# A change to a kernel

A Trainium2 kernel in raw Bass. Each change is traced through the code before it is run; then its result is given, and at the end why.

## The inputs

The reference program's inputs, by name, type and shape:

~~~text
L0_attn_x: float32 [2, 2048, 512]
L0_attn_Wq: float32 [512, 2048]
L0_attn_Wk: float32 [512, 2048]
L0_attn_Wv: float32 [512, 2048]
L0_attn_Wa: float32 [512, 16]
L0_attn_ba: float32 [16]
L0_attn_Wb: float32 [512, 16]
L0_attn_bb: float32 [16]
L0_attn_Wg: float32 [512, 2048]
L0_attn_Wo: float32 [2048, 512]
L0_attn_qcw: float32 [2048, 4]
L0_attn_qcb: float32 [2048]
L0_attn_kcw: float32 [2048, 4]
L0_attn_kcb: float32 [2048]
L0_attn_vcw: float32 [2048, 4]
L0_attn_vcb: float32 [2048]
L0_attn_ln_w: float32 [128]
L0_attn_ln_b: float32 [128]
L0_ffn_topk_idx: int32 [2, 256, 4]
L0_ffn_topk_weight: float32 [2, 256, 4]
L0_ffn_gate_weight: float32 [16, 352, 512]
L0_ffn_up_weight: float32 [16, 352, 512]
L0_ffn_down_weight: float32 [16, 512, 352]
~~~

## The kernel

This version passes the check below. Parts that the changes do not touch are left out, as marked.

~~~python
from contextlib import ExitStack
import concourse.bass as bass
import concourse.mybir as mybir
F32 = mybir.dt.float32
F32R = mybir.dt.float32r
I32 = mybir.dt.int32
ALU = mybir.AluOpType
ACT = mybir.ActivationFunctionType
P = 128
B, T, HID = 2, 2048, 512
H, D = 16, 128
KS = 4
NT = B * T
KC = HID // P
C = 128
G = 4
GT = G * C
GROUPS = T // GT
NG = NT // GT
NH = B * H
E, I, TOPK = 16, 352, 4
# ... lines 22 to 24 left out
SB = 16
TB = 32
NB = P // SB
STEPS = 38
UNROLL = 3
CHAIN = {1: 0, 6: 1, 8: 2, 11: 3, 15: 4, 18: 5, 19: 6, 22: 7, 23: 8, 26: 9, 30: 10, 36: 11}
PIECES = [len(range(-(-48 * i // STEPS), -(-48 * (i + 1) // STEPS))) for i in range(STEPS)]
PJ_OF = [[0, 1, 2, 0], [1, 2, 0, 1], [2, 0, 1, 2], [0, 1, 2, 1]]
# ... lines 33 to 43 left out
PLACE_AT = {30: (0, 1), 7: (2, 3)}
TN_PLACE_AT = 6
# ... lines 46 to 51 stand in the diff
def wait(eng, sem, value):
    if isinstance(value, int) and value <= 0:
        return
    eng.wait_ge(sem, value)
def fixed(eng, value, most):
    return value if isinstance(value, int) else eng.snap(eng.to_reg(value), max_val=most)
def loop(eng, n, turn):
    turn(0)
    with eng.Fori(1, n) as i:
        turn(i)
def program(nc, x, Wq, Wk, Wv, Wab, bab, Wg, Wo, taps, ln_w, ln_b, topk_idx, topk_weight, gate_up, down, out):
# ... lines 63 to 70 stand in the diff
        scale_d = nc.dram_tensor("scale_d", (NG, H, GT), F32, kind="Internal").ap()
        oT_d = nc.dram_tensor("oT_d", (NH, P, T), F32, kind="Internal").ap()
        base_d = nc.dram_tensor("base_d", (P // SB, 2, SB, G * SB), F32, kind="Internal").ap()
        x_rows = x.rearrange("b t n -> (b t) n")
        out_rows = out.rearrange("b t n -> (b t) n")
        ident = sb("ident", [P, 2, P])
        pow_half = sb("pow_half", [P, G])
        moe = sb("moe", [P, GT // P, HID])
        bank = [ctx.enter_context(nc.psum_tensor(f"bank{i}", [P, 512], F32)) for i in range(8)]
        x0 = (sb("x0_hi", [P, KC, GT], F32R), sb("x0_lo", [P, KC, GT], F32R))
# ... lines 81 to 92 stand in the diff
    TT = GT // P
    with ExitStack() as ctx:
        def sb(name, shape, dt=F32):
            return ctx.enter_context(nc.sbuf_tensor(name, shape, dt))
        def sem(name):
            return ctx.enter_context(nc.semaphore(name))
        x_hi, x_lo = x0
        w_hi, w_lo = w_cut
# ... lines 101 to 133 left out
        x_loaded = sem("x_loaded")
# ... lines 135 to 138 left out
        xn_done = sem("xn_done")
# ... lines 140 to 163 left out
        h_done = sem("h_done")
        h_hi_done = sem("h_hi_done")
# ... lines 166 to 171 stand in the diff
        END = E // 2 - 1
        def parts(g):
            return (x_hi, x_lo) if isinstance(g, int) and g == 0 else (xT_hi, xT_lo)
        block = ctx.enter_context(nc.Block())
        @block.sync
        def _(sp):
            def load_x(g):
                sp.dma_start(x_in[:], x_rows[bass.ds(g * GT, GT), :].rearrange("(i p) n -> p i n", p=P))\
                  .then_inc(x_loaded, 16)
            def load_expert(i):
                e = fixed(sp, i & (E - 1), E - 1)
                wait(sp, gu_lo_done, i)
                sp.dma_start(gu_raw[:], gate_up[bass.ds(e, 1)].rearrange("o (k p) n -> p (o k) n", p=P))\
                  .then_inc(gu_loaded, 16)
                wait(sp, dn_lo_done, i)
                sp.dma_start(dn_raw[:, 0:2], down[bass.ds(e, 1), 0:2 * P].rearrange("o (k p) n -> p (o k) n", p=P))\
                  .then_inc(dn_loaded, 16)
                sp.dma_start(dn_raw[0:I - 2 * P, 2], down[bass.ds(e, 1), 2 * P:I].rearrange("o p n -> (o p) n"))\
                  .then_inc(dn_loaded, 16)
            def store(g):
                hi, lo = parts(g)
                wait(sp, hi_done, g * TT + TT)
                sp.dma_start(xT_hi_d[bass.ds(g, 1)].rearrange("o p k t -> (o p) k t"), hi[:].bitcast(F32))\
                  .then_inc(xT_stored, 16)
                wait(sp, ab_done, g + 1)
                wait(sp, lo_done, g * TT + TT)
                sp.dma_start(xT_lo_d[bass.ds(g, 1)].rearrange("o p k t -> (o p) k t"), lo[:].bitcast(F32))\
                  .then_inc(xT_stored, 16)
                for part, dst in enumerate(gates_d[0:2]):
                    sp.dma_start(dst[bass.ds(g, 1)].rearrange("o h t -> (o h) t"), ab[part * H:(part + 1) * H, :])\
                      .then_inc(ab_stored, 16)
                wait(sp, gam_done, (g + 1) * G)
                sp.dma_start(gates_d[2][bass.ds(g, 1)].rearrange("o h t -> (o h) t"), gam[:].rearrange("h c t -> h (c t)"))\
                  .then_inc(ab_stored, 16)
# ... lines 206 to 211 stand in the diff
            wait(sp, dn_cleared, 1)
            load_expert(0)
# ... lines 214 to 224 stand in the diff
                load_expert(2 * j + 2)
                store(j)
            wait(sp, xn_done, END * TT)
            load_expert(2 * END + 1)
            load_x(END)
# ... lines 230 to 235 stand in the diff
            pool.memset(ident[:], 0.0).then_inc(const_built, 1)
            pool.memset(pow_half[:], -0.5).then_inc(const_built, 1)
            wait(pool, const_built, 2)
            for c in range(2):
                pool.affine_select(out=ident[:, c], in_=ident[:, c], compare_op=ALU.not_equal, fill=1.0, base=0,
# ... lines 241 to 243 left out
            def cut_low(e, q):
                wait(pool, dn_hi_done, e + 1)
                pool.tensor_tensor(dn_lo[:, q], dn_raw[:], dn_hi[:, q].bitcast(F32), ALU.subtract)\
                    .then_inc(dn_lo_done, 1)
            def deviation(g):
                wait(pool, veps_done, 2 * g + 2)
                pool.tensor_tensor(rstd[:], veps[:], pow_half[:], ALU.pow).then_inc(rstd_done, 1)
            def low(g, tiles):
                hi, lo = parts(g)
                for i in tiles:
# ... lines 254 to 257 left out
                    pool.tensor_tensor(lo[:, :, cols], xT[:, :, cols], hi[:, :, cols].bitcast(F32),
                                       ALU.subtract).then_inc(lo_done, 1)
# ... lines 260 to 266 stand in the diff
                        n = IC[m][1]
# ... lines 268 to 273 stand in the diff
                        cut_low(e + 1, 1 - q)
                    if group and q == 0:
# ... lines 276 to 283 stand in the diff
                pool.tensor_tensor(w_lo[:, i], w_raw[:, i], w_hi[:, i].bitcast(F32), ALU.subtract).then_inc(w_lo_done, 1)
            turn(END, final=True)
        @block.vector
        def _(dve):
            def statistics(g):
                last = TT - 1
                for i in range(TT):
                    if i == 0:
                        wait(dve, x_loaded, g * 16 + 16)
# ... lines 293 to 335 left out
            def cut_low(e, q):
                wait(dve, gu_hi_done, e + 1)
                dve.tensor_tensor(gu_lo[:, q], gu_raw[:], gu_hi[:, q].bitcast(F32), ALU.subtract)\
                   .then_inc(gu_lo_done, 1)
            cut_low(0, 0)
            gammas(0)
            def turn(j, group=True, final=False):
                for q in range(2):
                    e = 2 * j + q
                    for m in range(NM):
                        n = IC[m][1]
                        wait(dve, gated_done, NM * e + m + 1)
                        wait(dve, h_lo_done, NM * e)
                        dve.tensor_tensor(h[0:n, m], gated[0:n, m % 2], bank[2 * (m % 2) + 1][0:n, :], ALU.mult)\
                           .then_inc(h_done, 1)
                    if not (final and q == 1):
                        cut_low(e + 1, 1 - q)
                    if group and q == 0:
                        statistics(j)
                    if final and q == 1:
                        gammas(j)
                    for t in range(TT):
                        wait(dve, down_done, TT * e + t + 1)
                        wait(dve, moe_done, TT * e + 1)
                        dve.scalar_tensor_tensor(out=moe[:, t], in0=DOWN[t][:], scalar=route[:, t, bass.ds(e, 1)],
                                                 in1=moe[:, t], op0=ALU.mult, op1=ALU.add).then_inc(moe_done, 1)
                    if group and q == 0:
                        normalise(j)
                    if group and q == 1 and not final:
                        gammas(j)
# ... lines 366 to 370 left out
        def _(act):
            def cut_high(e, q):
                wait(act, gu_loaded, 16 * e + 16)
                act.activation(gu_hi[:, q], gu_raw[:], ACT.Copy).then_inc(gu_hi_done, 1)
                wait(act, dn_loaded, 32 * e + 32)
                act.activation(dn_hi[:, q], dn_raw[:], ACT.Copy).then_inc(dn_hi_done, 1)
            def take(g, tiles):
                for i in tiles:
# ... lines 379 to 386 left out
                    act.activation(parts(g)[0][:, :, cols], tile, ACT.Copy).then_inc(hi_done, 1)
            def gates(g):
                wait(act, z_done, g + 1)
                wait(act, ab_stored, g * 64)
                act.activation(ab[:], PREP[0][0:2 * H, :], ACT.Sigmoid, bias=bab_s[:, 0:1]).then_inc(ab_done, 1)
            take(0, range(TT))
# ... lines 393 to 399 stand in the diff
                        n = IC[m][1]
                        wait(act, gu_done, NM * e + m + 1)
                        wait(act, h_done, NM * e + max(m - 1, 0))
                        act.activation(gated[0:n, m % 2], bank[2 * (m % 2)][0:n, :], ACT.Silu).then_inc(gated_done, 1)
# ... lines 404 to 417 stand in the diff
                act.activation(w_hi[:, i], w_raw[:, i], ACT.Copy).then_inc(w_hi_done, 1)
            turn(END, final=True)
        @block.tensor
        def _(pe):
            def turn_tiles(g, tiles):
                for i in tiles:
                    wait(pe, xn_done, g * TT + i + 1)
# ... lines 425 to 440 left out
            def turn(j, group=True, final=False):
                for q in range(2):
# ... lines 443 to 445 left out
                    for m in range(NM):
# ... lines 447 to 450 left out
                        for u in range(2):
                            dst = bank[2 * (m % 2) + u][0:n, :]
# ... lines 453 to 466 left out
                    for m in range(NM):
# ... lines 468 to 472 left out
                        for t in range(TT):
                            dst, rows = DOWN[t][:], slice(t * P, (t + 1) * P)
# ... lines 475 to 480 left out
                    if group and q == 1 and not final:
                        gates(j)
            turn(0, group=False)
# ... lines 484 to 490 stand in the diff
        def sb(name, shape, dt=F32):
            return ctx.enter_context(nc.sbuf_tensor(name, shape, dt))
        def sem(name):
            return ctx.enter_context(nc.semaphore(name))
# ... lines 495 to 497 left out
        sel = sb("sel", [P, G, SB])
# ... lines 499 to 506 stand in the diff
        conv = [sb(f"conv{i}", [P, GT + KS - 1]) for i in range(3)]
# ... lines 508 to 530 left out
        TT = sb("TT", [P, 3, G, C])
# ... lines 532 to 534 left out
        S = sb("S", [P, D])
# ... lines 536 to 542 left out
        on = sb("on", [P, G, D])
        oT = sb("oT", [P, GT])
        oG = sb("oG", [P, GT])
        PJ, WL, WH, TR, CO = bank[0:3], bank[3], bank[4], bank[5], bank[6:8]
# ... lines 547 to 549 left out
        x_loaded = [sem(f"hx_loaded{g}") for g in range(GROUPS)]
        w_loaded = [sem(f"w_loaded{i}") for i in range(NPROJ)]
        tap_loaded = sem("tap_loaded")
        alpha_loaded = [sem(f"alpha_loaded{i}") for i in range(2)]
        beta_loaded = [sem(f"beta_loaded{i}") for i in range(2)]
# ... lines 555 to 560 stand in the diff
        mid_done = sem("mid_done")
# ... lines 562 to 568 left out
        silu_done = sem("silu_done")
        tanh_done = sem("tanh_done")
# ... lines 571 to 584 left out
        whi_done = sem("whi_done")
        wlo_done = sem("wlo_done")
# ... lines 587 to 598 left out
        conv_done = sem("conv_done")
# ... lines 600 to 613 left out
        def turns(eng, turn):
# ... lines 615 to 617 left out
            turn(eng, -1, 3, 11, False, True, True, True, True, False)
            for g in range(GROUPS):
                turn(eng, 0, g, g, True, True, True, True, True, g > 0)
            with nc.Fori(1, NH - 1, UNROLL, engines=bass.OrderedEngineSet([eng.engine]), hint_back_edge=True) as h3:
                for j in range(UNROLL):
# ... lines 623 to 630 stand in the diff
            return at
# ... lines 632 to 637 left out
        def cut_head(hh, g):
# ... lines 639 to 645 stand in the diff
        def _(sp):
            def load_x(b, g):
                group = b * GROUPS + g
                sp.dma_start(x_hi[g][:].bitcast(F32), xT_hi_d[group]).then_inc(x_loaded[g], 16)
                sp.dma_start(x_lo[g][:].bitcast(F32), xT_lo_d[group]).then_inc(x_loaded[g], 16)
            def load_w(i, h):
                sp.dma_start(w_raw[:, i], weights[i][:, bass.ds(h * D, D)].rearrange("(k p) n -> p k n", p=P))\
                  .then_inc(w_loaded[i], 16)
# ... lines 654 to 675 left out
            def spread(hh, g, d):
                at = counter(hh, g)
                for half in range(2):
                    if half == 0:
                        sp.wait_ge(lc_done, at(1, d + 1))
                    sp.dma_start(base_d[:, half], Lc[:].rearrange("p c t -> p (c t)")).then_inc(base_stored, 16)
                sp.wait_ge(base_stored, at(32, d + 1))
# ... lines 683 to 689 stand in the diff
                if not (isinstance(hh, int) and after[0] >= NH):
                    wait(sp, s_done, at(4, 0, 1))
                    load_gamma(*after)
# ... lines 693 to 700 stand in the diff
                    sp.wait_ge(decay_done, at(1, 5))
# ... lines 702 to 708 stand in the diff
                        sp.wait_ge(wlo_done, hh * NPROJ + (i + 1))
# ... lines 710 to 715 stand in the diff
                    sp.dma_start(oT_d[bass.ds(where, 1), :, gw * GT:(gw + 1) * GT].rearrange("o p t -> (o p) t"), oG[:])\
                      .then_inc(o_stored, 16)
# ... lines 718 to 721 left out
            sp.dma_start(lnw[:], ln_w).then_inc(ln_loaded, 16)
            sp.dma_start(lnb[:], ln_b).then_inc(ln_loaded, 16)
# ... lines 724 to 745 left out
            for g in range(GROUPS):
                turn(H - 2, g, x_next={1: 0, 2: 1, 3: 2}.get(g))
            for g in range(GROUPS):
                turn(H - 1, g, x_next={0: 3}.get(g))
            batch[0] = 1
            with sp.Fori(H, NH - 2) as hh:
# ... lines 752 to 762 stand in the diff
            n = 0
# ... lines 764 to 766 left out
            pool.memset(oT[:, 0:P], 0.0).then_inc(built, 1)
            pool.memset(q_gamma[:, 0, 0:1], 0.0).then_inc(x_loaded[0], 32)
# ... lines 769 to 771 left out
            part = oT[:, 0:P].rearrange("p (q r) -> p q r", r=TB)[:, :, 0:SB]
            pool.memset(part, 1.0).then_inc(built, 1)
            n += 1
            blocks = same[:].rearrange("p (q r) -> p q r", r=SB)
# ... lines 776 to 789 left out
            def cut_low(i, value):
# ... lines 791 to 797 stand in the diff
                    if s in SOLVE_AT and (proj if s > STEPS // 2 else inv):
# ... lines 799 to 837 left out
                    if ln and s == OG_AT:
                        pool.wait_ge(oT_done, at(1, 0))
                        wait(pool, o_stored, at(16, -1))
                        pool.wait_ge(gate_done, at(1, 0))
                        pool.tensor_tensor(oG[:], oT[:], gT[:, (n - 1) % 6], ALU.mult).then_inc(oG_done, 1)
# ... lines 843 to 848 stand in the diff
            dve.memset(S[:], 0.0).then_inc(s_done, 1)
            for c in range(G):
                dve.tensor_reduce(sel[:, c], ident[:, 0].rearrange("p (q i) -> p i q", i=SB), mybir.AxisListType.X,
                                  ALU.add).then_inc(sel_built, 1)
# ... lines 853 to 855 left out
            dve.tensor_reduce(same_c[:], same[:].rearrange("p (q t) -> p t q", t=TB), mybir.AxisListType.X, ALU.add)\
               .then_inc(compact_built, 1)
# ... lines 858 to 864 stand in the diff
                    if late and s == AT_AT:
# ... lines 866 to 870 left out
                    if g == 0 and s == 0 and proj and not (isinstance(hh, int) and hh < 0):
# ... lines 872 to 877 stand in the diff
                        for c in range(G):
                            dve.bn_stats(stats[:, c], o[:, (g - 1) % 2, c]).then_inc(stats_done, 1)
                    if ln and s == K_AT:
                        dve.wait_ge(stats_done, at(4, 0))
                    if late and s == K_AT:
# ... lines 883 to 966 left out
        def _(act):
            def cut_high(i, loads):
                act.wait_ge(w_loaded[i], loads)
# ... lines 970 to 976 stand in the diff
                w32 = WH[:, GT // 2:GT // 2 + GT // 8].rearrange("p (c t) -> p c t", c=G // 2)
                for s in range(STEPS):
                    if s == VSILU_AT and inv:
                        act.wait_ge(conv_done, at(9, 4))
                        wait(act, v_turned, at(1, 1))
                        act.activation(vT[:, n % 3], conv[2][:, 0:GT], ACT.Silu, bias=tap[:, 2, KS:KS + 1])\
                           .then_inc(silu_done, 1)
                        act.wait_ge(proj_done, at(NPROJ, 4))
# ... lines 985 to 1070 left out
                    if proj and s == QSILU_AT:
# ... lines 1072 to 1074 left out
                        act.activation(qT[:, (n + 4) % 3], conv[1][:, 0:GT], ACT.Silu, bias=tap[:, 1, KS:KS + 1])\
                           .then_inc(silu_done, 1)
                    if ln and s == OT_AT:
                        act.wait_ge(o_turned, at(1, 0))
                        wait(act, oG_done, at(1, -1))
                        act.activation(oT[:], TR[:], ACT.Identity, bias=lnb[:, 0:1], scale=lnw[:, 0:1])\
                           .then_inc(oT_done, 1)
                    if (g, s) in CUT_AT and cut_head(hh, g) is not None:
                        i = CUT_AT[g, s]
# ... lines 1084 to 1093 stand in the diff
                def bank_waits(i):
                    back, user = PJ_FREED[g][i]
                    if user == 3:
                        wait(pe, tanh_done, at(1, 5 - back))
                    else:
                        wait(pe, conv_done, at(9, 4 - back, 3 * user + 3))
                def project_some(pieces):
                    for _ in range(pieces):
                        i, j = divmod(sent[0], 3 * KC)
                        k, part = divmod(j, 3)
                        sent[0] += 1
                        dst = PJ[PJ_OF[g][i]][:]
                        if j == 0:
                            bank_waits(i)
                            if i == 0 and not (isinstance(hh, int) and hh < 0 and g == 0):
                                pe.wait_ge(x_loaded[g], (((hh + 1) >> 4) + 1) * 32)
                            if not (isinstance(hh, int) and hh < 0):
# ... lines 1111 to 1116 stand in the diff
                    if v == 0 and inv:
                        pe.wait_ge(tn_done, at(2, 3, 1))
                        if late:
                            pe.wait_ge(at_done, at(1, 2))
                    if v == 0 and mid:
# ... lines 1122 to 1170 left out
                def chain_step(k):
                    c, r = divmod(k, 3)
                    w = CO[c % 2]
                    first, final = g == 0 and c == 0, g == 3 and c == 3
# ... lines 1175 to 1204 left out
                for s in range(STEPS):
                    if late and s == A_AT:
                        pe.wait_ge(silu_done, at(3, 1, 2))
# ... lines 1208 to 1212 left out
                        last.then_inc(a_done, 1)
                    if s in VISIT_AT:
# ... lines 1215 to 1224 stand in the diff
                        if inv:
                            pe.wait_ge(lt_done, at(1, 4))
                        wait(pe, oT_done, at(1, -1))
                        for c in range(G - 1 if g == 2 else G):
                            last = pe.transpose(TR[:, chunk(c)], kT[:, (n + 1) % 6, chunk(c)], ident[:, 0])
                        last.then_inc(k_turned, 1)
                    if late and s == VT_AT:
                        pe.wait_ge(silu_done, at(3, 2))
# ... lines 1233 to 1246 left out
                    if ln and s == ON_TURN_AT:
# ... lines 1248 to 1250 left out
                        elif late:
                            pe.wait_ge(v_done, at(1, 2))
                        wait(pe, oT_done, at(1, -1))
                        for c in range(G):
# ... lines 1255 to 1278 stand in the diff
        o_lo_done = sem("o_lo_done")
        tile_done = sem("tile_done")
        x_moe_done = sem("x_moe_done")
# ... lines 1282 to 1333 stand in the diff
        @block.vector
        def _(dve):
# ... lines 1336 to 1342 stand in the diff
                if isinstance(j, int) and j < MOE_PAIRS:
                    dve.tensor_tensor(x_t[:, q], x_t[:, q], moe[:, 2 * j + q], ALU.add).then_inc(x_moe_done, 1)
                    wait(dve, x_moe_done, 2 * j + q + 1)
                wait(dve, tile_done, 2 * j + q + 1)
                wait(dve, y_stored[q], 16 * j)
                dve.tensor_tensor(y[:, q], bank[q][:], x_t[:, q], ALU.add).then_inc(y_done, 1)
            def turn(j, last=False):
                cut(j, 1)
                finish(j, 0)
                if not last:
# ... lines 1353 to 1362 stand in the diff
                turn(j)
            turn(PAIRS - 1, last=True)
        @block.tensor
        def _(pe):
            def turn(j):
                for q in range(2):
                    wait(pe, o_hi_done, 2 * j + q + 1)
# ... lines 1370 to 1380 stand in the diff
    import numpy as np
    import concourse.bacc as bacc
    from concourse import mybir as _mybir
    from concourse.bass_utils import run_bass_kernel_spmd
    a = {n.removeprefix("L0_"): np.asarray(v) for n, v in inputs.items()}
# ... lines 1386 to 1408 left out
~~~

## The check

Each version is built for the chip and then run in the instruction-level simulator with its race detector on. The run must end, and the outputs must be finite and agree with the reference within bounds. A version can fail by a data race, a semaphore race, a deadlock, NaN or inf, wrong values, a read of memory that it has not written, or a refusal by the build. The simulator fills memory that was never written with NaN and refuses most reads of bytes that still belong to an earlier tile.

## Change 1, to the kernel above

~~~diff
--- before.py
+++ after.py
@@ -46,6 +46,9 @@
 MT32_AT, TT64_AT, MT64_AT, TT128_AT = 21, 4, 27, 6
 O_AT = {16: 0, 28: 1, 29: 2, 1: 3}
 TAP_AT = {14: 0, 17: 1, 28: 2}
+TILES, TILE0 = 4, 4
+TILE_CUT_AT = {12: (0, 1), 22: (1, 1), 31: (2, 1), 4: (3, 0)}
+TILE_AT = 2
 CUT_AT = {(3, 20): 0, (3, 23): 1, (3, 36): 2, (0, 18): 3}
 SOLVE_PER = 2 * (SB - 1)
 BUILT = 12
@@ -63,8 +66,8 @@
     with ExitStack() as ctx:
         def sb(name, shape, dt=F32):
             return ctx.enter_context(nc.sbuf_tensor(name, shape, dt))
-        xT_hi_d = nc.dram_tensor("xT_hi_d", (NG, P, KC, GT), F32, kind="Internal").ap()
-        xT_lo_d = nc.dram_tensor("xT_lo_d", (NG, P, KC, GT), F32, kind="Internal").ap()
+        xT_hi_d = nc.dram_tensor("xT_hi_d", (NG + GROUPS, P, KC, GT), F32, kind="Internal").ap()
+        xT_lo_d = nc.dram_tensor("xT_lo_d", (NG + GROUPS, P, KC, GT), F32, kind="Internal").ap()
         alpha_d = nc.dram_tensor("alpha_d", (NG, H, GT), F32, kind="Internal").ap()
         beta_d = nc.dram_tensor("beta_d", (NG, H, GT), F32, kind="Internal").ap()
         gamma_d = nc.dram_tensor("gamma_d", (NG, H, G * (1 + C)), F32, kind="Internal").ap()
@@ -81,12 +84,16 @@
         w_raw = sb("w_raw", [P, 4, KC, D])
         w_cut = (sb("w_hi", [P, 4, KC, D], F32R), sb("w_lo", [P, 4, KC, D], F32R))
         weights = (Wk, Wq, Wv, Wg)
-        inputs = (x_rows, Wab, bab, topk_idx, topk_weight, gate_up, down)
+        wo_rows = Wo.rearrange("(r k p) n -> r p k n", p=P, k=KC)
+        inputs = (x_rows, wo_rows, Wab, bab, topk_idx, topk_weight, gate_up, down)
         prepare(nc, bank, ident, pow_half, moe, x0, w_raw, w_cut, weights, inputs, (xT_hi_d, xT_lo_d), (alpha_d, beta_d, gamma_d, scale_d))
-        heads(nc, bank, ident, pow_half, xT_hi_d, xT_lo_d, (alpha_d, beta_d, gamma_d, scale_d), base_d, oT_d, x0, w_raw, w_cut, weights, taps, ln_w, ln_b)
-        project(nc, bank, moe, x_rows, oT_d, Wo, out_rows)
+        x_hi = [x0[0]] + [sb(f"hx_hi{g}", [P, KC, GT], F32R) for g in range(1, GROUPS)]
+        x_lo = [x0[1]] + [sb(f"hx_lo{g}", [P, KC, GT], F32R) for g in range(1, GROUPS)]
+        heads(nc, bank, ident, pow_half, xT_hi_d, xT_lo_d, (alpha_d, beta_d, gamma_d, scale_d), base_d, oT_d, x_hi, x_lo, w_raw, w_cut, weights, taps, ln_w, ln_b,
+              x_rows, out_rows)
+        project(nc, bank, moe, x_rows, oT_d, x_hi, x_lo, w_raw, w_cut, out_rows)
 def prepare(nc, bank, ident, pow_half, moe, x0, w_raw, w_cut, weights, inputs, xT_d, gates_d):
-    x_rows, Wab, bab, topk_idx, topk_weight, gate_up, down = inputs
+    x_rows, wo_rows, Wab, bab, topk_idx, topk_weight, gate_up, down = inputs
     xT_hi_d, xT_lo_d = xT_d
     DOWN, PREP = (bank[4], bank[5], bank[2], bank[3]), bank[6:8]
     NM = len(IC)
@@ -166,6 +173,10 @@
         h_lo_done = sem("h_lo_done")
         down_done = sem("down_done")
         moe_done = sem("moe_done")
+        wo_loaded = sem("wo_loaded")
+        wo_hi_done = sem("wo_hi_done")
+        wo_lo_done = sem("wo_lo_done")
+        wo_stored = sem("wo_stored")
         w_loaded = sem("pw_loaded")
         w_hi_done = sem("pw_hi_done")
         w_lo_done = sem("pw_lo_done")
@@ -206,6 +217,13 @@
                 wait(sp, scale_done, g + 1)
                 sp.dma_start(gates_d[3][bass.ds(g, 1)].rearrange("o h t -> (o h) t"), scale[:].rearrange("h c t -> h (c t)"))\
                   .then_inc(ab_stored, 16)
+            def load_wo(r):
+                wait(sp, wo_lo_done, 4 * r)
+                sp.dma_start(w_raw[:].rearrange("p k c d -> p k (c d)"), wo_rows[r]).then_inc(wo_loaded, 16)
+            def store_wo(r):
+                for part, done, dst in ((w_hi, wo_hi_done, xT_hi_d), (w_lo, wo_lo_done, xT_lo_d)):
+                    wait(sp, done, 4 * r + 4)
+                    sp.dma_start(dst[NG + r], part[:].bitcast(F32).rearrange("p k c d -> p k (c d)")).then_inc(wo_stored, 16)
             load_x(0)
             sp.dma_start(wab[:], Wab.rearrange("(k p) n -> p k n", p=P)).then_inc(small_loaded, 16)
             sp.dma_start(bab_s[:], bab).then_inc(small_loaded, 16)
@@ -214,11 +232,24 @@
             sp.dma_start(idx[:], topk_idx.rearrange("(t p) k -> p t k", p=P)).then_inc(top_loaded, 16)
             sp.dma_start(top_w[:], topk_weight.rearrange("(t p) k -> p t k", p=P)).then_inc(top_loaded, 16)
             store(0)
+            load_wo(0)
             load_expert(1)
             load_expert(2)
+            store_wo(0)
+            load_wo(1)
+            wait(sp, xn_done, TT)
+            load_expert(3)
+            load_x(1)
+            store_wo(1)
+            load_wo(2)
+            load_expert(4)
+            store_wo(2)
+            load_wo(3)
+            store(1)
+            store_wo(3)
             for i in range(4):
                 sp.dma_start(w_raw[:, i], weights[i][:, 0:D].rearrange("(k p) n -> p k n", p=P)).then_inc(w_loaded, 16)
-            with sp.Fori(1, END) as j:
+            with sp.Fori(2, END) as j:
                 wait(sp, xn_done, j * TT)
                 load_expert(2 * j + 1)
                 load_x(j)
@@ -230,6 +261,7 @@
             store(END)
             wait(sp, xT_stored, NG * 32)
             wait(sp, ab_stored, NG * 64)
+            wait(sp, wo_stored, GROUPS * 32)
         @block.gpsimd
         def _(pool):
             pool.memset(dn_raw[:, 2], 0.0).then_inc(dn_cleared, 1)
@@ -260,7 +292,13 @@
             deviation(0)
             low(0, range(TT))
             cut_low(0, 0)
-            def turn(j, group=True, final=False):
+            def wo_low(r, blocks):
+                for i in blocks:
+                    wait(pool, wo_stored, 32 * r)
+                    wait(pool, wo_hi_done, 4 * r + i + 1)
+                    pool.tensor_tensor(w_lo[:, i], w_raw[:, i], w_hi[:, i].bitcast(F32), ALU.subtract)\
+                        .then_inc(wo_lo_done, 1)
+            def turn(j, group=True, final=False, wo=False):
                 for q in range(2):
                     e = 2 * j + q
                     for m in range(NM):
@@ -268,6 +306,8 @@
                         wait(pool, h_hi_done, NM * e + m + 1)
                         pool.tensor_tensor(h_lo[0:n, m], h[0:n, m], h_hi[0:n, m].bitcast(F32), ALU.subtract)\
                             .then_inc(h_lo_done, 1)
+                        if wo:
+                            wo_low(e, ((0,), (1,), (2, 3))[m])
                         if final and q == 1 and m < 2:
                             low(j, (2 * m, 2 * m + 1))
                     if not (final and q == 1):
@@ -276,8 +316,9 @@
                         deviation(j)
                     if group and q == 1 and not final:
                         low(j, range(TT))
-            turn(0, group=False)
-            with pool.Fori(1, END) as j:
+            turn(0, group=False, wo=True)
+            turn(1, wo=True)
+            with pool.Fori(2, END) as j:
                 turn(j)
             wait(pool, w_hi_done, 4)
             for i in range(4):
@@ -393,7 +434,12 @@
             cut_high(0, 0)
             wait(act, small_loaded, 32)
             gates(0)
-            def turn(j, group=True, final=False):
+            def wo_high(r, blocks):
+                for i in blocks:
+                    wait(act, wo_stored, 32 * r)
+                    wait(act, wo_loaded, 16 * r + 16)
+                    act.activation(w_hi[:, i], w_raw[:, i], ACT.Copy).then_inc(wo_hi_done, 1)
+            def turn(j, group=True, final=False, wo=False):
                 for q in range(2):
                     e = 2 * j + q
                     for m in range(NM):
@@ -404,14 +450,17 @@
                         wait(act, h_done, NM * e + m + 1)
                         wait(act, down_done, TT * e)
                         act.activation(h_hi[0:n, m], h[0:n, m], ACT.Copy).then_inc(h_hi_done, 1)
+                        if wo:
+                            wo_high(e, ((0,), (1,), (2, 3))[m])
                         if group and q == 1 and m < 2:
                             take(j, (2 * m, 2 * m + 1))
                     if not (final and q == 1):
                         cut_high(e + 1, 1 - q)
                     if group and q == 1:
                         gates(j)
-            turn(0, group=False)
-            with act.Fori(1, END) as j:
+            turn(0, group=False, wo=True)
+            turn(1, wo=True)
+            with act.Fori(2, END) as j:
                 turn(j)
             wait(act, w_loaded, 64)
             for i in range(4):
@@ -484,7 +533,8 @@
             with pe.Fori(1, END) as j:
                 turn(j)
             turn(END, final=True)
-def heads(nc, bank, ident, pow_half, xT_hi_d, xT_lo_d, gates_d, base_d, oT_d, x0, w_raw, w_cut, weights, taps, ln_w, ln_b):
+def heads(nc, bank, ident, pow_half, xT_hi_d, xT_lo_d, gates_d, base_d, oT_d, x_hi, x_lo, w_raw, w_cut, weights, taps, ln_w, ln_b,
+          x_rows, out_rows):
     NPROJ = len(weights)
     alpha_d, beta_d, gamma_d, scale_d = gates_d
     with ExitStack() as ctx:
@@ -499,8 +549,6 @@
         none = sb("none", [P, KS - 1])
         lnw = sb("lnw", [P, 1])
         lnb = sb("lnb", [P, 1])
-        x_hi = [x0[0]] + [sb(f"hx_hi{g}", [P, KC, GT], F32R) for g in range(1, GROUPS)]
-        x_lo = [x0[1]] + [sb(f"hx_lo{g}", [P, KC, GT], F32R) for g in range(1, GROUPS)]
         w_hi, w_lo = w_cut
         tap_next = sb("tap_next", [P, 3, KS + 1])
         tap = sb("tap", [P, 3, KS + 1])
@@ -555,6 +603,10 @@
         gamma_loaded = [sem(f"gamma_loaded{i}") for i in range(2)]
         scale_loaded = [sem(f"scale_loaded{i}") for i in range(2)]
         o_stored = sem("o_stored")
+        xt_loaded = sem("xt_loaded")
+        y_done = sem("hy_done")
+        y_stored = sem("hy_stored")
+        quarter_loaded = sem("quarter_loaded")
         proj_done = sem("proj_done")
         a_done = sem("a_done")
         step_done = sem("step_done")
@@ -623,8 +675,8 @@
                     for g in range(GROUPS):
                         turn(eng, h3 + j, g, (4 + 4 * j + g) % 12, True, True, True, True, True, True)
             for g in range(GROUPS):
-                turn(eng, NH - 1, g, 4 + g, True, g < 3, g < 2, g < 1, False, True)
-            turn(eng, NH, 0, 8, False, False, False, False, False, True)
+                turn(eng, NH - 1, g, 4 + g, True, g < 3, g < 2, g < 1, False, True, tile=g)
+            turn(eng, NH, 0, 8, False, False, False, False, False, True, tile=TILES)
         def counter(hh, g):
             def at(per, d, c=0):
                 return hh * (GROUPS * per) + ((g + d) * per + c)
@@ -639,7 +691,7 @@
             ahead = hh + (2 if g == 3 else 1)
             if not isinstance(ahead, int):
                 return ahead
-            return ahead if 1 <= ahead < NH else None
+            return ahead if 1 <= ahead <= NH else None
         def row_loads(hh, g):
             return (hh * (GROUPS // 2)) * 16 + (g // 2 + 1) * 16
         @block.sync
@@ -683,7 +735,22 @@
                 row = SB * G * SB
                 sp.dma_start(Lb[:].rearrange("p i c t -> p (i c t)"),
                              bass.AP(base_d.tensor, 0, [[row, P // 8], [0, 8], [1, row]])).then_inc(base_loaded, 16)
-            def turn(hh, g, x_next=None, after_next=True):
+            oT = oT_d.rearrange("(b h) p t -> b p h t", b=B)
+            def load_quarter(i, j, done):
+                sp.dma_start(w_raw[:, i], oT[0, :, KC * i:KC * i + KC, j * P:(j + 1) * P]).then_inc(done, 16)
+            def load_tile(j):
+                for i in range(NPROJ):
+                    sp.wait_ge(wlo_done, (NH + j - 2) * NPROJ + i + 1)
+                    if j < TILES:
+                        load_quarter(i, TILE0 + j, w_loaded[i])
+                    else:
+                        load_quarter(i, 0, quarter_loaded)
+            def load_xt(j):
+                sp.dma_start(conv[j % 3][:, 0:GT], x_rows[(TILE0 + j) * P:(TILE0 + j + 1) * P, :]).then_inc(xt_loaded, 16)
+            def store_y(j):
+                sp.wait_ge(y_done, j + 1)
+                sp.dma_start(out_rows[(TILE0 + j) * P:(TILE0 + j + 1) * P, :], conv[j % 3][:, 0:GT]).then_inc(y_stored, 16)
+            def turn(hh, g, x_next=None, b_next=1, after_next=True, tile=None):
                 at = counter(hh, g)
                 after = (hh, g + 1) if g < 3 else (hh + 1, 0)
                 later = (hh + 1, g + 2) if g < 2 else (hh + 2, g - 2)
@@ -693,8 +760,8 @@
                     wait(sp, r_done, at(4, 0))
                     load_scale(*after)
                 if x_next is not None:
-                    sp.wait_ge(proj_done, NPROJ * ((H - 1) * GROUPS + x_next + 1))
-                    load_x(1, x_next)
+                    sp.wait_ge(proj_done, NPROJ * ((b_next * H - 1) * GROUPS + x_next + 1))
+                    load_x(b_next, x_next)
                 if not (isinstance(hh, int) and later[0] >= NH):
                     sp.wait_ge(diag_b_done, at(1, 5))
                     load_beta(*later)
@@ -702,7 +769,10 @@
                     load_alpha(*later)
                 if not (isinstance(hh, int) and hh == NH - 1):
                     spread(hh, g, 4)
-                if g == 1 and after_next:
+                if isinstance(hh, int) and hh == NH - 2 and g == 1:
+                    sp.wait_ge(o_stored, 16 * H * GROUPS)
+                    load_tile(0)
+                elif g == 1 and after_next:
                     h2 = (hh + 2) & (H - 1)
                     h2 = fixed(sp, h2, H - 1)
                     for i in range(NPROJ):
@@ -710,6 +780,17 @@
                         load_w(i, h2)
                     sp.wait_ge(tap_copied, hh + 2)
                     load_tap(h2)
+                if tile is not None:
+                    if tile == 0:
+                        sp.wait_ge(silu_done, NH * GROUPS * 3)
+                        for j in range(3):
+                            load_xt(j)
+                    else:
+                        store_y(tile - 1)
+                    load_tile(tile + 1)
+                    if tile == 2:
+                        sp.wait_ge(y_stored, 16)
+                        load_xt(3)
                 if not (isinstance(hh, int) and hh == 0 and g == 0):
                     sp.wait_ge(oG_done, at(1, 0))
                     where, gw = (hh, g - 1) if g > 0 else (hh - 1, 3)
@@ -752,11 +833,14 @@
                 for g in range(GROUPS):
                     turn(hh, g)
             for g in range(GROUPS):
-                turn(NH - 2, g)
+                turn(NH - 2, g, x_next={1: 0, 2: 1, 3: 2}.get(g), b_next=2)
             for g in range(GROUPS):
-                turn(NH - 1, g, after_next=False)
+                turn(NH - 1, g, x_next={0: 3}.get(g), b_next=2, after_next=False, tile=g)
+            store_y(TILES - 1)
             sp.wait_ge(oG_done, NH * GROUPS)
             sp.dma_start(oT_d[NH - 1, :, 3 * GT:4 * GT], oG[:]).then_inc(o_stored, 16)
+            sp.wait_ge(quarter_loaded, 16 * NPROJ)
+            sp.wait_ge(y_stored, 16 * TILES)
             sp.wait_ge(o_stored, 16 * NH * GROUPS)
         @block.gpsimd
         def _(pool):
@@ -791,7 +875,7 @@
                 pool.wait_ge(whi_done, value)
                 pool.tensor_tensor(w_lo[:, i], w_raw[:, i], w_hi[:, i].bitcast(F32), ALU.subtract).then_inc(wlo_done, 1)
             pool.wait_ge(compact_built, 2)
-            def turn(pool, hh, g, n, chain, late, mid, inv, proj, ln):
+            def turn(pool, hh, g, n, chain, late, mid, inv, proj, ln, tile=None):
                 at = counter(hh, g)
                 par, cur = (g + 1) % 2, g % 2
                 for s in range(STEPS):
@@ -843,6 +927,10 @@
                     if (g, s) in CUT_AT and cut_head(hh, g) is not None:
                         i = CUT_AT[g, s]
                         cut_low(i, (cut_head(hh, g) - 1) * NPROJ + (i + 1))
+                    if tile is not None and s in TILE_CUT_AT:
+                        i, j = TILE_CUT_AT[s][0], tile + TILE_CUT_AT[s][1]
+                        if 0 < j < TILES:
+                            cut_low(i, (NH + j - 1) * NPROJ + (i + 1))
             turns(pool, turn)
         @block.vector
         def _(dve):
@@ -858,7 +946,7 @@
             dve.tensor_reduce(mask_c[:], oT[:, 0:P].rearrange("p (q t) -> p t q", t=TB), mybir.AxisListType.X, ALU.add)\
                .then_inc(compact_built, 1)
             dve.wait_ge(compact_built, 2)
-            def turn(dve, hh, g, n, chain, late, mid, inv, proj, ln):
+            def turn(dve, hh, g, n, chain, late, mid, inv, proj, ln, tile=None):
                 at = counter(hh, g)
                 par, cur = (g + 1) % 2, g % 2
                 for s in range(STEPS):
@@ -872,6 +960,11 @@
                         dve.wait_ge(tap_loaded, (hh + 2) * 16)
                         dve.wait_ge(silu_done, at(3, 4))
                         dve.tensor_copy(tap[:], tap_next[:]).then_inc(tap_copied, 1)
+                    if tile and s == TILE_AT:
+                        dve.wait_ge(proj_done, (NH * GROUPS + tile) * NPROJ)
+                        dve.wait_ge(xt_loaded, 16 * (3 if tile < 4 else 4))
+                        y = conv[(tile - 1) % 3][:, 0:GT]
+                        dve.tensor_tensor(y, PJ[(tile - 1) % 3][:], y, ALU.add).then_inc(y_done, 1)
                     if ln and s == BN_AT:
                         dve.wait_ge(o_copied, at(4, 0))
                         wait(dve, on_done, at(4, -1))
@@ -970,7 +1063,7 @@
                 act.activation(w_hi[:, i], w_raw[:, i], ACT.Copy).then_inc(whi_done, 1)
             act.wait_ge(built, BUILT)
             act.wait_ge(ln_loaded, 32)
-            def turn(act, hh, g, n, chain, late, mid, inv, proj, ln):
+            def turn(act, hh, g, n, chain, late, mid, inv, proj, ln, tile=None):
                 at = counter(hh, g)
                 par, cur = (g + 1) % 2, g % 2
                 w64 = WH[:, 0:GT // 4].rearrange("p (c t) -> p c t", c=G // 2)
@@ -1084,10 +1177,15 @@
                         h = cut_head(hh, g)
                         act.wait_ge(proj_done, (h - 1) * (GROUPS * NPROJ) + (3 * NPROJ + i + 1))
                         cut_high(i, h * 16)
+                    if tile is not None and s in TILE_CUT_AT:
+                        i, j = TILE_CUT_AT[s][0], tile + TILE_CUT_AT[s][1]
+                        if 0 < j < TILES:
+                            act.wait_ge(proj_done, (NH * GROUPS + j - 1) * NPROJ + i + 1)
+                            cut_high(i, (NH + j) * 16)
             turns(act, turn)
         @block.tensor
         def _(pe):
-            def turn(pe, hh, g, n, chain, late, mid, inv, proj, ln):
+            def turn(pe, hh, g, n, chain, late, mid, inv, proj, ln, tile=None):
                 at = counter(hh, g)
                 par, cur = (g + 1) % 2, g % 2
                 sent = [0]
@@ -1111,6 +1209,24 @@
                                 pe.wait_ge(wlo_done, hh * NPROJ + (i + 1))
                         a, b = ((w_hi, x_hi[g]), (w_hi, x_lo[g]), (w_lo, x_hi[g]))[part]
                         last = pe.matmul(dst, a[:, i, k], b[:, k], start=(j == 0), stop=(j == 3 * KC - 1))
+                        if j == 3 * KC - 1:
+                            last.then_inc(proj_done, 1)
+                def out_some(pieces):
+                    for _ in range(pieces):
+                        i, j = divmod(sent[0], 3 * KC)
+                        k, part = divmod(j, 3)
+                        sent[0] += 1
+                        if j == 0:
+                            if i == 0:
+                                wait(pe, y_done, tile - 2)
+                                pe.wait_ge(conv_done, (NH * GROUPS - 1) * 9 + (9 if tile else 3))
+                                if tile:
+                                    pe.wait_ge(tanh_done, NH * GROUPS)
+                            pe.wait_ge(x_loaded[i], (B + 1) * 32)
+                            pe.wait_ge(wlo_done, (NH + tile - 1) * NPROJ + (i + 1))
+                        a, b = ((w_hi, x_hi[i]), (w_hi, x_lo[i]), (w_lo, x_hi[i]))[part]
+                        last = pe.matmul(PJ[tile % 3][:], a[:, i, k], b[:, k], start=(i == 0 and j == 0),
+                                         stop=(i == NPROJ - 1 and j == 3 * KC - 1))
                         if j == 3 * KC - 1:
                             last.then_inc(proj_done, 1)
                 def visit_waits(v):
@@ -1215,10 +1331,14 @@
                         visit_waits(VISIT_AT[s])
                     if proj:
                         project_some(1)
+                    if tile is not None and tile < TILES:
+                        out_some(1)
                     if s in VISIT_AT:
                         visit(VISIT_AT[s])
                     if proj:
                         project_some(PIECES[s] - 1)
+                    if tile is not None and tile < TILES:
+                        out_some(PIECES[s] - 1)
                     if chain and s in CHAIN:
                         chain_step(CHAIN[s])
                     if late and s == KT_AT:
@@ -1255,24 +1375,20 @@
                             last = pe.transpose(TR[:, chunk(c)], on[:, c], ident[:, 0])
                         last.then_inc(o_turned, 1)
             turns(pe, turn)
-def project(nc, bank, moe, x_rows, oT_d, Wo, out_rows):
-    HQ = 4
+def project(nc, bank, moe, x_rows, oT_d, wo_hi, wo_lo, w_raw, w_cut, out_rows):
+    DONE = TILES // 2
     with ExitStack() as ctx:
         def sb(name, shape, dt=F32):
             return ctx.enter_context(nc.sbuf_tensor(name, shape, dt))
         def sem(name):
             return ctx.enter_context(nc.semaphore(name))
-        wo_raw = sb("wo_raw", [P, H, HID])
-        wo_hi = sb("wo_hi", [P, H, HID], F32R)
-        wo_lo = sb("wo_lo", [P, H, HID], F32R)
-        o_raw = sb("o_raw", [P, 2, H, P])
-        o_hi = sb("o_hi", [P, 2, H, P], F32R)
-        o_lo = sb("o_lo", [P, 2, H, P], F32R)
+        def tile_of_heads(tile):
+            return tile[:].rearrange("p i k d -> p (i k) d")
+        o_raw = [tile_of_heads(w_raw), sb("o_raw", [P, H, P])[:]]
+        o_hi = [tile_of_heads(w_cut[0]), sb("o_hi", [P, H, P], F32R)[:]]
+        o_lo = [tile_of_heads(w_cut[1]), sb("o_lo", [P, H, P], F32R)[:]]
         x_t = sb("x_t", [P, 2, HID])
         y = sb("y", [P, 2, HID])
-        wo_loaded = [sem(f"wo_loaded{k}") for k in range(H // HQ)]
-        wo_hi_done = sem("wo_hi_done")
-        wo_lo_done = sem("wo_lo_done")
         o_loaded = [sem(f"o_loaded{q}") for q in range(2)]
         x_loaded = [sem(f"xr_loaded{q}") for q in range(2)]
         o_hi_done = sem("o_hi_done")
@@ -1282,52 +1398,47 @@
         y_done = sem("y_done")
         y_stored = [sem(f"y_stored{q}") for q in range(2)]
         oT = oT_d.rearrange("(b h) p t -> b p h t", b=B)
-        PAIRS = NT // P // 2
+        PAIRS = NT // P // 2 - DONE
         MOE_PAIRS = GT // P // 2
         block = ctx.enter_context(nc.Block())
         @block.sync
         def _(sp):
             def load_o(b, i, q):
-                sp.dma_start(o_raw[:, q], oT[bass.ds(b, 1), :, :, bass.ds(i * (2 * P) + q * P, P)]
+                sp.dma_start(o_raw[q], oT[bass.ds(b, 1), :, :, bass.ds(i * (2 * P) + q * P, P)]
                              .rearrange("o p h t -> (o p) h t")).then_inc(o_loaded[q], 16)
-            load_o(0, 0, 0)
-            wo_rows = Wo.rearrange("(h p) n -> p h n", p=P)
-            for k in range(H // HQ):
-                sp.dma_start(wo_raw[:, k * HQ:(k + 1) * HQ], wo_rows[:, k * HQ:(k + 1) * HQ]).then_inc(wo_loaded[k], 16)
-            def turn(b, i, begun=False):
-                j = b * (PAIRS // B) + i
+            def turn(j, b, i, begun=False):
                 for q in range(2):
                     if not (begun and q == 0):
                         wait(sp, o_lo_done, 2 * j + q - 1)
                         load_o(b, i, q)
                     wait(sp, y_done, 2 * j + q - 1)
-                    sp.dma_start(x_t[:, q], x_rows[bass.ds(j * (2 * P) + q * P, P), :]).then_inc(x_loaded[q], 16)
-            turn(0, 0, begun=True)
-            with sp.Fori(1, PAIRS // B) as i:
-                turn(0, i)
-            with sp.Fori(0, PAIRS // B) as i:
-                turn(1, i)
+                    sp.dma_start(x_t[:, q], x_rows[bass.ds(b * T + i * (2 * P) + q * P, P), :]).then_inc(x_loaded[q], 16)
+            turn(0, 0, 0, begun=True)
+            turn(1, 0, 1)
+            with sp.Fori(MOE_PAIRS, T // P // 2 - DONE) as j:
+                turn(j, 0, j + DONE)
+            with sp.Fori(T // P // 2 - DONE, PAIRS) as j:
+                turn(j, 1, j - (T // P // 2 - DONE))
         @block.gpsimd
         def _(pool):
-            def turn(j):
+            def turn(j, i):
                 for q in range(2):
                     wait(pool, y_done, 2 * j + q + 1)
-                    pool.dma_start(out_rows[bass.ds(j * (2 * P) + q * P, P), :], y[:, q]).then_inc(y_stored[q], 16)
-            loop(pool, PAIRS, turn)
+                    pool.dma_start(out_rows[bass.ds(i * (2 * P) + q * P, P), :], y[:, q]).then_inc(y_stored[q], 16)
+            for j in range(MOE_PAIRS):
+                turn(j, j)
+            with pool.Fori(MOE_PAIRS, PAIRS) as j:
+                turn(j, j + DONE)
             for q in range(2):
                 wait(pool, y_stored[q], 16 * PAIRS)
         @block.scalar
         def _(act):
-            wait(act, o_loaded[0], 16)
-            act.activation(o_hi[:, 0], o_raw[:, 0], ACT.Copy).then_inc(o_hi_done, 1)
-            for i in range(0, H, HQ):
-                act.wait_ge(wo_loaded[i // HQ], 16)
-                act.activation(wo_hi[:, i:i + HQ], wo_raw[:, i:i + HQ], ACT.Copy).then_inc(wo_hi_done, 1)
+            act.activation(o_hi[0], o_raw[0], ACT.Copy).then_inc(o_hi_done, 1)
             def turn(j, skip=0):
                 for q in range(skip, 2):
-                    wait(act, o_loaded[q], 16 * j + 16)
+                    wait(act, o_loaded[q], 16 * j + 16 * q)
                     wait(act, tile_done, 2 * j + q - 1)
-                    act.activation(o_hi[:, q], o_raw[:, q], ACT.Copy).then_inc(o_hi_done, 1)
+                    act.activation(o_hi[q], o_raw[q], ACT.Copy).then_inc(o_hi_done, 1)
             turn(0, skip=1)
             with act.Fori(1, PAIRS) as j:
                 turn(j)
@@ -1336,7 +1447,7 @@
             def cut(j, q):
                 wait(dve, o_hi_done, 2 * j + q + 1)
                 wait(dve, tile_done, 2 * j + q - 1)
-                dve.tensor_tensor(o_lo[:, q], o_raw[:, q], o_hi[:, q].bitcast(F32), ALU.subtract)\
+                dve.tensor_tensor(o_lo[q], o_raw[q], o_hi[q].bitcast(F32), ALU.subtract)\
                    .then_inc(o_lo_done, 1)
             def finish(j, q):
                 wait(dve, x_loaded[q], 16 * j + 16)
@@ -1353,10 +1464,6 @@
                     cut(j + 1, 0)
                 finish(j, 1)
             cut(0, 0)
-            for i in range(0, H, HQ):
-                wait(dve, wo_hi_done, i // HQ + 1)
-                dve.tensor_tensor(wo_lo[:, i:i + HQ], wo_raw[:, i:i + HQ], wo_hi[:, i:i + HQ].bitcast(F32),
-                                  ALU.subtract).then_inc(wo_lo_done, 1)
             for j in range(MOE_PAIRS):
                 turn(j)
             with dve.Fori(MOE_PAIRS, PAIRS - 1) as j:
@@ -1370,11 +1477,10 @@
                     wait(pe, o_lo_done, 2 * j + q + 1)
                     wait(pe, y_done, 2 * j + q - 1)
                     for i in range(H):
-                        if isinstance(j, int) and j == 0 and q == 0 and i % HQ == 0:
-                            pe.wait_ge(wo_lo_done, i // HQ + 1)
-                        pe.matmul(bank[q][:], o_hi[:, q, i], wo_hi[:, i], start=(i == 0), stop=False)
-                        pe.matmul(bank[q][:], o_hi[:, q, i], wo_lo[:, i], start=False, stop=False)
-                        last = pe.matmul(bank[q][:], o_lo[:, q, i], wo_hi[:, i], start=False, stop=(i == H - 1))
+                        r, k = divmod(i, KC)
+                        pe.matmul(bank[q][:], o_hi[q][:, i], wo_hi[r][:, k], start=(i == 0), stop=False)
+                        pe.matmul(bank[q][:], o_hi[q][:, i], wo_lo[r][:, k], start=False, stop=False)
+                        last = pe.matmul(bank[q][:], o_lo[q][:, i], wo_hi[r][:, k], start=False, stop=(i == H - 1))
                     last.then_inc(tile_done, 1)
             loop(pe, PAIRS, turn)
 def kernel(**inputs):
~~~

### Trace

1. The diff in order.
- Constants: `TILES, TILE0`, `TILE_CUT_AT`, `TILE_AT`.
- `xT_hi_d`/`xT_lo_d` grow from 8 to 12 groups. `wo_rows` is added, and `x_hi`/`x_lo` move out of `heads`.
- `prepare`: semaphores `wo_loaded/hi/lo/stored`, `load_wo`/`store_wo` through `w_raw`, `w_hi`, `w_lo`; turn 1 is unrolled on sync, gpsimd and scalar.
- `heads`: `tile=` arguments, `cut_head` admits NH, semaphores `xt_loaded`, `hy_done`, `hy_stored`, `quarter_loaded`; `load_tile`, `load_xt`, `store_y`, the batch-2 `load_x`, the cuts at `TILE_CUT_AT`, a vector add on `PJ` and `conv`, and `out_some`.
- `project`: Wo loading goes, o slot 0 becomes `w_raw`/`w_cut`, and the pair indices are renumbered.

2. Wo staging. `Wo` is 2048 x 512, so `wo_rows[r]` is [128, 4, 512], four blocks. `w_raw` viewed as `p k (c d)` is the same shape, and so is `xT_hi_d[NG + r]`. For r=0, scalar cuts after `wo_loaded` 16, gpsimd after `wo_hi_done` i+1, and stores wait for 4. For r=1, `load_wo(1)` waits `wo_lo_done` 4, and both cutters wait `wo_stored` 32 before overwriting. For r=3 the cutters wait 96. Both stores of r-1 must add in full to reach 32*r, so no mixture meets it.

3. Who protects the last Wo store? After `store_wo(3)` sync issues the four `w_raw` loads. Scalar then does `wait(act, w_loaded, 64)` and writes `w_hi[:, i]`, while `wo_stored` 128 is waited only by sync at the end. Printed, only queue position orders the store's read of `w_hi` before that write. The Trainium skill's DMA page says that, within one SDMA engine's queue, a later descriptor's completion guarantees that an earlier one finished reading. Both transfers span 128 partitions, hence 16 engines. The silicon order therefore holds, but no wait on `wo_stored` states it: perhaps a weak point under a race detector.

4. Weight counts for tile 0. Sync at hh=30, g=1 runs `load_tile(0)`, waiting `wlo_done` (32-2)*4+i+1 = 121..124, which is head 31's cuts. The earlier `h2` load for this turn is replaced, so `w_loaded[i]` reaches 32*16 = 512, the amount `cut_high(i, h * 16)` asks with h=32. The tap load is dropped there; the last copy is at hh=30 and needs 512, supplied by hh=29. Counts agree.

5. Wo reload into x tiles. `load_x(2, g)` waits `proj_done` 4*(31*4+g+1), so head 31 group g has been projected. Each batch adds 32 to `x_loaded[g]`, and `out_some` waits 96. Layout: `w_hi[:, i, k]` is [d, 128 tokens] of head 4i+k, and `x_hi[i][:, k]` holds Wo rows (4i+k)*128+p. The product is [128, 512], right for one bank.

6. Banks. Tile 0 uses PJ[0] after `conv_done` 127*9+3; the last group's first projection, in PJ[0], has then been consumed. Tiles 1 and 2 wait for all nine convolutions and `tanh_done` 128. Tile 3 reuses PJ[0] after `y_done` 1. These close.

7. Is the order of cuts consistent with the counters? `whi_done` and `wlo_done` are single running counts, so the waits assume the order t0 i0..i3, then t1 i0. Tile 0's cuts come from `CUT_AT`: (3,20), (3,23), (3,36) in turn (30,3) give i=0,1,2, reaching 127. The remaining one, `(0, 18): 3`, falls in turn (31,0), where `cut_head(31, 0)` = 32 is admitted.

8. That same turn is called with `tile=0`. `TILE_CUT_AT` has `12: (0, 1)`: i=0, j=0+1=1, and `0 < j < TILES` holds. Entry `4: (3, 0)` gives j=0 and is skipped. So step 12 cuts tile 1 quarter 0 before step 18 cuts tile 0 quarter 3.

9. Trip by hand on scalar. At s=12, `proj_done` 513 (tile 0, i=0 consumed) and `w_loaded[0]` 528 are met, and the cut makes `whi_done` 128. At s=18, `proj_done` 512 holds; the cut of tile 0 quarter 3 makes 129.

10. On gpsimd at s=12, `cut_low(0, (32 + 1 - 1) * 4 + 1)` waits `whi_done` 129, which only scalar's s=18 cut supplies. It then writes `w_lo[:, 0]` and raises `wlo_done` to 128. At s=18, `cut_low(3, 128)` reads `w_raw[:, 3]`, writes `w_lo[:, 3]` and raises 129.

11. TensorE for tile 0, i=3 waits `wlo_done` (32+0-1)*4+3+1 = 128, then reads `w_lo[:, 3]`. That count is reached by tile 1 quarter 0's low cut. The write of `w_lo[:, 3]` is increment 129, still ahead on gpsimd. No other wait in `out_some` names it: `x_loaded`, `conv_done`, `tanh_done` and `y_done` say nothing of it. The read and the write are unordered.

12. Sync meets the same count. `load_tile(1)` for i=3 waits (32+1-2)*4+3+1 = 128 and then writes `w_raw[:, 3]` by DMA. Gpsimd's s=18 subtract still has to read `w_raw[:, 3]` for tile 0. Nothing orders these two either. Later trips recover: t1 i1 is increment 130, as its users expect.

13. Could a hang come first? Gpsimd at s=12 depends on scalar reaching s=18, and scalar at s=12 depends on `load_tile(1)`, which follows `silu_done` 384 from `VSILU_AT` in this turn. The value of `VSILU_AT` and scalar's work at s=13..18 are in lines left out, so a cycle is possible but not shown.

14. `sp.wait_ge(y_stored, 16)` at tile 2 follows the issue of `store_y(1)`, with no wait between the two stores. The skill warns that two in-flight DMAs on one semaphore can jointly fill the first's count. `load_xt(3)` overwrites `conv[0]`, the first store's source. At most this is a later and lesser fault.

15. `project`: slot 0 is filled by `quarter_loaded` in `heads`, waited to 64 by sync there. Scalar's `16 * j + 16 * q` matches one fewer load for q=0. Pairs 2 and 3 are skipped, and they lie outside `moe`'s four tiles. This closes.

16. Ranking: the quarter-3 miscount holds on every schedule that reaches it, and step 3's unordered store would be reported under the same heading. The hang rests on unseen lines, and the possible `y_stored` mixture comes later. The forecast is a data race, on `w_lo[:, 3]` or `w_raw[:, 3]` if not already on `w_hi`.

Verdict before the run: it fails with a data race (chance of passing: 7 in 100).

### Result

The version failed with a data race.

~~~text
RaceCondition: Single-core race (core 0)
WRITE(w_raw) without proper synchronization with prior op READ(w_raw) which is Pool instruction #4873, but this WRITE is only synchronized with Pool instructions through #4871. The current op is SDMA packets on HWDGE queue of SP (qSPDynamicHW) engines 0,1,2,3,4,5,6,7,8,9,10,11,12,13,14,15 (#1329 on engine 0).
Prior Instruction I-5584 :  PL TensorTensor wait:S[whi_done]>=128 out=[dt.float32r@w_lo_set+1536:[[2048, 128], [1, 512]]] in=[dt.float32@w_raw_set+1536:[[2048, 128], [1, 512]], dt.float32@w_hi_set+1536:[[2048, 128], [1, 512]]] op=AluOpType.subtract  update:S[wlo_done]++1
Current Instruction I-2883 :  SP DMACopy wait:S[wlo_done]>=128 out=[dt.float32@w_raw_set+1536:[[2048, 128], [128, 4], [1, 128]]] in=[dt.float32@oT_d_set+3146368:[[2048, 128], [262144, 4], [1, 128]]] queue=qSPDynamicHW mode=Copy oob_is_err=True cce_op=AluOpType.bypass single_packet=False ant_dge_precooked=True  update:S[w_loaded3]+=16
~~~

## Trying a fix

Steps 8, 10 and 12 found it. I-5584, Pool #4873, is `cut_low(3, 128)`, reading `w_raw` at +1536. I-2883 is the quarter-3 DMA of `load_tile(1)`. Its `wlo_done` 128 comes from tile 1 quarter 0. Entry `12: (0, 1)` is moved behind step 18's cut; step 14's `y_stored` wait is moved too.

~~~diff
--- before.py
+++ after.py
@@ -48,5 +48,5 @@
 TAP_AT = {14: 0, 17: 1, 28: 2}
 TILES, TILE0 = 4, 4
-TILE_CUT_AT = {12: (0, 1), 22: (1, 1), 31: (2, 1), 4: (3, 0)}
+TILE_CUT_AT = {20: (0, 1), 22: (1, 1), 31: (2, 1), 4: (3, 0)}
 TILE_AT = 2
 CUT_AT = {(3, 20): 0, (3, 23): 1, (3, 36): 2, (0, 18): 3}
@@ -787,8 +787,9 @@
                             load_xt(j)
                     else:
+                        if tile == 2:
+                            sp.wait_ge(y_stored, 16)
                         store_y(tile - 1)
                     load_tile(tile + 1)
                     if tile == 2:
-                        sp.wait_ge(y_stored, 16)
                         load_xt(3)
                 if not (isinstance(hh, int) and hh == 0 and g == 0):
~~~

In turn (31, 0) both cutters now take tile 0 quarter 3 at step 18 as increment 128 and tile 1 quarter 0 at step 20 as 129. TensorE and `load_tile(1)` then wait for the right cut. Later turns keep the order 3, 0, 1, 2. The `y_stored` wait now precedes the second store. No count changes and no new cycle shows in the printed lines; a hidden reader of `conv`, or the tail in `project`, is the remaining risk. Chance of passing: 77 in 100.

The patched version passed the check.

The pass bears out the reordered cut: counts 128 and 129 now name the quarters their waits mean, so the entry at step 20 cures the race; it was not run on a chip. The `y_stored` hunk is not proven needed: queue order already put `load_xt(3)`'s write after the first store's read where both share a ring. It gives up the possible overlap of the first two stores.

## Why change 1 failed

The rule is the code's own counting convention: a running count proves a given quarter only while the cuts run in the order that the waited values assume. Before the change `CUT_AT` was the one series of cuts in the turns, and it took each head's quarters as 0, 1, 2 in group 3 and 3 in the next group 0, so every count named its quarter.

A chip could be harmed: the Trainium skill's architecture page calls unsynchronised concurrent access a real hazard, and TensorE's wait could also pass while `w_lo[:, 3]` still holds head 31's values (likely, not run).

The trace in hindsight. The forecast before the first run was right, by the reported pair: steps 8 to 10 found the swapped order and step 12 named the DMA. Step 16 is false in "step 3's unordered store would be reported": the patched version keeps those lines, and the checker did not object. Step 14 is false in "no wait between the two stores": `store_y(1)` waits `y_done` 2 and `load_tile(2)` waits `wlo_done`, though none of the printed waits between is on `y_stored`. The patched version moves that wait ahead of `store_y(1)`. Step 13's hang, left open on unseen lines, did not come first: `wlo_done` reached 128, so scalar had passed step 12 and gpsimd's wait on scalar's step 18 had been met. Step 4's load totals rest partly on left-out initial loads.

To carry over. When a change adds or moves producers of a running semaphore count, list every increment in issue order on that engine and check that each waited value names the intended one, above all in the first turn where old and new producers mix.
